# A change to a kernel

A Trainium2 kernel in raw Bass. Each change is traced through the code before it is run; then its result is given, and at the end why.

## The inputs

The reference program's inputs, by name, type and shape:

~~~text
L0_attn_x: float32 [8, 1024, 256]
L0_attn_Wq: float32 [256, 128]
L0_attn_Wk: float32 [256, 128]
L0_attn_Wv: float32 [256, 256]
L0_attn_Wg: float32 [256, 256]
L0_attn_Wgk1: float32 [256, 16]
L0_attn_Wgk2: float32 [16, 128]
L0_attn_bgk2: float32 [128]
L0_attn_Wout: float32 [256, 256]
L0_attn_rms_w: float32 [64]
L0_ffn_ln1_w: float32 [256]
L0_ffn_ln2_w: float32 [256]
L0_ffn_wq: float32 [256, 256]
L0_ffn_wk: float32 [256, 256]
L0_ffn_wv: float32 [256, 256]
L0_ffn_wo: float32 [256, 256]
L0_ffn_gate_w: float32 [8, 256]
L0_ffn_w1: float32 [8, 512, 256]
L0_ffn_w2: float32 [8, 256, 512]
L0_ffn_w3: float32 [8, 512, 256]
~~~

## The kernel

This version passes the check below. Parts that the changes do not touch are left out, as marked.

~~~python
from contextlib import ExitStack
import concourse.bass as bass
from concourse import mybir
def stage_semaphore(nc, stage, name):
    sem = nc.alloc_semaphore(name)
    stage.semaphores.append(sem)
    return sem
class Stage(ExitStack):
    def __init__(self, nc):
        super().__init__()
        self.nc, self.semaphores = nc, []
    def __exit__(self, *error):
# ... lines 13 to 17 left out
def gla_and_projections(nc, ctx, x, Wq, Wk, Wv, Wg, Wgk1, Wgk2, bgk2, Wout, rms_w,
                        ln1_w, wq, wk, wv, x1_d, norm, qk_d, v_d, pair0, n_batches=8):
    P, D, T = 128, 256, 4
# ... lines 21 to 27 left out
    def sb(name, shape, dt=f32):
        return ctx.enter_context(nc.sbuf_tensor("a_" + name, shape, dt))
# ... lines 30 to 54 left out
    S = sb("S", [P, NC + 1, DV])
# ... lines 56 to 71 left out
    names = ("w_in", "consts0", "consts", "filled", "zero", "wT_ps", "wT_hi", "wT_done", "gk_ps", "gk1T_done", "raw_done", "front_hi", "front_done",
             "x_in0", "x_in1", "x_in2", "st_done", "mv_done", "rstd_eps", "rstd_done", "xn_done", "xT_ps", "xT_done", "xTl_done",
# ... lines 74 to 87 left out
    def _(sp):
# ... lines 89 to 120 left out
        def load_first_pair():
# ... lines 122 to 125 left out
            for h in range(2):
                for tile, parts in zip((pair0.qst, pair0.kst), pair0.rows(0, qk_d, h)):
                    for j, src in enumerate(parts):
# ... lines 129 to 143 left out
    def _(act):
        A = nc.scalar
        def input(f):
            if not 0 <= f < N:
                return
            act.wait_ge(s["xT_ps"], f + 1)
            A.copy(xT[:], p_f[:, 0:2]).then_inc(s["xT_done"], 1)
# ... lines 151 to 155 left out
        def outputs(h):
            if not 0 <= h < N:
                return
            A.copy(o_s[:].rearrange("p t d -> p (t d)"), p_g[:, 0:2].rearrange("p a c -> p (a c)")).then_inc(s["o_s_done"], 1)
# ... lines 160 to 168 left out
        def q_k(f):
# ... lines 170 to 172 left out
            A.copy(q_s[:], p_f[:, 0, :]).then_inc(s["q_done"], 1)
            act.wait_ge(s["k_ps"], f + 1)
            A.copy(k_s[:], p_f[:, 1, :]).then_inc(s["k_done"], 1)
        def values_and_gate(f, tiles):
            if not 0 <= f < N:
                return
            for t in tiles:
                act.wait_ge(s["vg_ps"], f * T + (t + 1))
                A.copy(V[:, t], p_f[:, VG_BANK[t], 0:D])
                A.activation(G[f % 2][:, t], p_f[:, VG_BANK[t], D:2 * D], ACT.Silu).then_inc(s["vg_taken"], 1)
# ... lines 183 to 196 left out
        def keys(f):
# ... lines 198 to 200 left out
            A.copy(khat[:], p_f[:, 3].rearrange("p (t c) -> p t c", t=T)).then_inc(s["khat_done"], 1)
# ... lines 202 to 207 left out
        def states(f, part):
# ... lines 209 to 213 left out
            for h in range(H):
                last = A.copy(Sbd[h * DK:(h + 1) * DK, 8 * part:8 * part + 8, h * DV:(h + 1) * DV], S[h * DK:(h + 1) * DK, 8 * part:8 * part + 8, :])
            last.then_inc(s["Sbd_done"], 1)
        def rounded(h, j):
# ... lines 218 to 222 left out
            A.copy(hi[:, j], p_g[:, j]).then_inc(s["hi_done"], 1)
        def values(h, pair):
# ... lines 225 to 229 left out
            for t in (2 * pair, 2 * pair + 1):
                last = A.copy(v_s[:, :, t, :].rearrange("p a (h e) -> p a h e", h=2)[:, :, :, 0:16],
# ... lines 232 to 253 left out
    def _(dve):
        V_ = nc.vector
# ... lines 256 to 272 left out
        def normalise(f):
# ... lines 274 to 276 left out
            for t in range(T):
                last = V_.tensor_scalar(xn[:, t], xin[:, f % 3, t], mv[:, t, 0:1], rstd[:, t:t + 1], ALU.subtract, ALU.mult)
            last.then_inc(s["xn_done"], 1)
        def input_low(f):
            if not 0 <= f < N:
                return
            dve.wait_ge(s["xT_done"], f + 1)
# ... lines 284 to 294 left out
        def outputs(h):
# ... lines 296 to 300 left out
            V_.tensor_tensor(ov, ov, rs[:].rearrange("p (a o) -> p a o", o=1).to_broadcast([P, T * H, DV]), ALU.mult).then_inc(s["on_done"], 1)
            dve.wait_ge(s["on_done"], h + 1)
            dve.wait_ge(s["vg_taken"], h * T + T)
            V_.tensor_tensor(o_s[:], o_s[:], G[h % 2][:], ALU.mult).then_inc(s["og_done"], 1)
        def gates(f):
# ... lines 306 to 311 left out
            V_.tensor_scalar(zm[:], zm[:], 1.0 / 16.0, -3.0, ALU.mult, ALU.max).then_inc(s["g1"], 1)
        def running_sums(f):
# ... lines 314 to 316 left out
            V_.tensor_tensor_scan(cum[:], keep[:], zm[:], 0.0, ALU.mult, ALU.add).then_inc(s["cum_done"], 1)
# ... lines 318 to 338 left out
        def decayed(f):
# ... lines 340 to 344 left out
            V_.tensor_tensor(kt[:], k_s[:], e_out[:], ALU.mult)
            V_.tensor_tensor(qt[:], q_s[:], e_in[:], ALU.mult).then_inc(s["qtkt"], 1)
        def attention_input(h):
# ... lines 348 to 350 left out
            for t in range(T):
                last = V_.tensor_scalar(xr[:, t], x1[:, t], mvb[:, t, 0:1], roots[:, 1, t:t + 1], ALU.subtract, ALU.mult)
# ... lines 353 to 361 left out
        def attention_input_low(h):
            if not 0 <= h < N:
                return
            for k in range(2):
                dve.wait_ge(s["xrT_done"], 2 * h + (k + 1))
                V_.scalar_tensor_tensor(xrTl[:, k], p_g[:, 2 + k], ln1w_s[:, k:k + 1], xrT[:, k].bitcast(f32), ALU.mult, ALU.subtract).then_inc(s["xrTl_done"], 1)
        def layer_norm(h):
# ... lines 369 to 372 left out
            V_.scalar_tensor_tensor(norm[:, h * T:(h + 1) * T, 1], mvb[:, :, 0], -1.0, roots[:, 0], ALU.mult, ALU.mult)
        def states(f):
# ... lines 375 to 385 left out
            for c in range(NC):
# ... lines 387 to 390 left out
                V_.scalar_tensor_tensor(S[:, c + 1], S[:, c], decay[:, c:c + 1], p_f[:, c % 4, (c // 4) * DV:(c // 4 + 1) * DV],
                                        ALU.mult, ALU.add).then_inc(s["S_step"], 1)
        def rests(h, parts):
            if not 0 <= h < N:
                return
            for j in parts:
# ... lines 397 to 435 left out
    def _(pool):
# ... lines 437 to 460 left out
        def key_tails(f):
# ... lines 462 to 465 left out
            g.tensor_tensor(kh[:], k_s[:], e_tail[:], ALU.mult).then_inc(s["kh_done"], 1)
        def input_roots(h):
# ... lines 468 to 470 left out
            g.tensor_scalar(roots[:, 1], mvb[:, :, 1], 1.0 + EPS, EPS * EPS, ALU.mult, ALU.add)
# ... lines 472 to 475 left out
        def queries(f):
# ... lines 477 to 480 left out
            g.tensor_tensor(qh[:], q_s[:], e_cum[:], ALU.mult).then_inc(s["qh_done"], 1)
# ... lines 482 to 496 left out
    def _(pe):
        mm, tr = nc.tensor.matmul, nc.tensor.transpose
# ... lines 499 to 510 left out
        for k in range(2):
            last = mm(p_g[:, 3, k * P:(k + 1) * P], Wgk1T[:, k * P:(k + 1) * P], Wgk2_s[:], start=True, stop=True)
        last.then_inc(s["gk_ps"], 1)
        pe.wait_ge(s["front_done"], 1)
        def product(out, wide, x, w, low_ready=None):
            terms = [(0, 0, 0), (0, 0, 1), (0, 1, 0), (0, 1, 1), (1, 0, 0), (1, 0, 1)]
            for i, (px, pw, k) in enumerate(terms):
                if i == 4 and low_ready:
                    pe.wait_ge(*low_ready)
                a, b = (x(px, k), w(pw, k)) if wide else (w(pw, k), x(px, k))
                last = mm(out, a, b, start=(i == 0), stop=(i == 5))
            return last
# ... lines 523 to 528 left out
        def input_transposes(f):
            if not 0 <= f < N:
                return
            pe.wait_ge(s["xn_done"], f + 1)
            if f > 0:
                pe.wait_ge(s["S_step"], f * NC)
            transposes(p_f[:, 0:2], xn, s["xT_ps"])
        def projection(f, name, bank, done):
            if not 0 <= f < N:
                return
            if name == "z":
                pe.wait_ge(s["xT_done"], f + 1)
            else:
                pe.wait_ge(s["xTl_done"], f + 1)
            product(p_f[:, bank, :], False, lambda part, k: (xT, xTl)[part][:, k, :], lambda part, k: W_f[part][:, k, COLUMNS[name]],
                    (s["xTl_done"], f + 1) if name == "z" else None).then_inc(s[done], 1)
        def values_and_gate(f, t):
# ... lines 546 to 549 left out
            product(p_f[:, VG_BANK[t], :], True, lambda part, k: (xT, xTl)[part][:, k, t * P:(t + 1) * P],
# ... lines 551 to 559 left out
        def scores(f):
# ... lines 561 to 565 left out
            for t in range(T):
                at = slice(t * P, (t + 1) * P)
                for h in range(H):
                    rows = slice(h * DK, (h + 1) * DK)
                    last = mm(p_f[:, h, at], kt[rows, at], qt[rows, at], start=True, stop=True)
                    if t == T - 1:
                        last.then_inc(s["AT_ps"], 1)
        def increments(f):
            if not 0 <= f < N:
                return
            for c in range(4):
                pe.wait_ge(s["AT_done"], f * T + (c + 1))
                for t in range(T):
                    for h in range(H):
                        rows = slice(c * C, (c + 1) * C)
                        last = mm(p_f[h * DK:(h + 1) * DK, c, t * DV:(t + 1) * DV], khat[rows, t, h * DK:(h + 1) * DK],
                                  V[rows, t, h * DV:(h + 1) * DV], start=True, stop=True)
            last.then_inc(s["inc_ps"], 1)
        def outputs(h, tiles):
# ... lines 585 to 590 left out
            for t in tiles:
                bank, at = t // 2, (t % 2) * D
                for c in range(4):
                    mm(p_g[c * C:(c + 1) * C, bank, at:at + D], qh[:, t * P + c * C:t * P + (c + 1) * C], Sbd[:, t * 4 + c, :],
                       start=True, stop=False, skip_group_check=True)
                for g in range(H):
                    last = mm(p_g[:, bank, at + g * DV:at + (g + 1) * DV], AT[:, g, t * P:(t + 1) * P], V[:, t, g * DV:(g + 1) * DV],
# ... lines 598 to 607 left out
        def output_projection(h):
# ... lines 609 to 611 left out
            for t in range(T):
                bank, at = t // 2, (t % 2) * D
                for k in range(2):
                    last = mm(p_g[:, bank, at:at + D], ogT[:, k, t * P:(t + 1) * P], Wout_s[:, k, :], start=(k == 0), stop=(k == 1))
# ... lines 616 to 621 left out
        def attention_projection(h, j):
# ... lines 623 to 626 left out
            product(p_g[:, j, :], False, lambda part, k: (xrT, xrTl)[part][:, k, :],
                    lambda part, k: wT[part][:, j // 2, k, (j % 2) * P:(j % 2 + 1) * P],
                    (s["xrTl_done"], 2 * h + 2) if j == 0 else None).then_inc(s["qk2_ps"], 1)
        def values(h, pair):
# ... lines 631 to 633 left out
            for t in (2 * pair, 2 * pair + 1):
                at = (t % 2) * D
                last = product(p_g[:, 2 + pair, at:at + D], True, lambda part, k: (xrT, xrTl)[part][:, k, t * P:(t + 1) * P],
                               lambda part, k: wT[part][:, 2, k, :])
            last.then_inc(s["v2_ps"], 1)
        for n in bodies:
# ... lines 640 to 658 left out
            input_transposes(n + 2)
class FirstPair:
# ... lines 661 to 665 left out
    def rows(pair, qk_d, h):
        q_rows = qk_d.rearrange("w c (g r) t -> g w c r t", r=32)
        return [[q_rows[pair, w, c, 16 * h:16 * h + 16, :] for c in parts] for w, parts in ((0, (0, 1, 0)), (1, (0, 0, 1)))]
def softmax_attention(nc, ctx, qk_d, v_d, o_d, rd_d, x1_d, wo, gate_w, ln2_w, pair0, ahead, n_batches=8):
    P, N, KT = 128, 1024, 8
    R = 64
# ... lines 672 to 680 left out
    def sb(name, shape, dt=f32):
        return ctx.enter_context(nc.sbuf_tensor("b_" + name, shape, dt))
# ... lines 683 to 723 left out
    def _(sp):
# ... lines 725 to 760 left out
        def body(pair, i, r, more1, more, more3):
# ... lines 762 to 790 left out
    def _(act):
# ... lines 792 to 794 left out
        def evacuate(n, half):
            act.wait_ge(s["pv_done"], n * KT + 2)
            act.wait_ge(s["o_free"], n + 1)
            nc.scalar.copy(oT[half][:], p_o[:]).then_inc(s["oT_done"], 1)
        negated(0, 0, EB - 1)
        def body(pair, i, r, more1, more, more3):
            for e in range(4 * KT):
# ... lines 802 to 807 left out
                if e == 4:
                    evacuate(pair, r % 2)
# ... lines 810 to 812 left out
        evacuate(PAIRS, 0)
    @block.gpsimd
    def _(pool):
# ... lines 816 to 840 left out
        def body(pair, i, r, more1, more, more3):
# ... lines 842 to 844 left out
            if more:
                split(pair + 2, r % 2)
            if more1:
                pool.wait_ge(s["o_stored"], pair * 16 + 16)
                pool.sem_inc(s["o_free"], 1)
        pairs(pool, body)
    @block.vector
    def _(dve):
        V_ = nc.vector
        dve.sem_inc(s["pv_done"], 1)
        dve.sem_inc(s["e_done"], 2)
        dve.sem_inc(s["m_red"], 2)
        dve.sem_inc(s["o_free"], 3)
        dve.sem_inc(s["hl_done"], 1)
# ... lines 859 to 881 left out
    def _(pe):
        mm, tr = nc.tensor.matmul, nc.tensor.transpose
        def max_half(pair, r, half):
# ... lines 885 to 888 left out
            mm(p_m[j % 2][:, kh * 512:(kh + 1) * 512], qst[r][rows(h), qt * P:(qt + 1) * P], kst[r][rows(h), kh * 512:(kh + 1) * 512], start=True, stop=True).then_inc(s["m_ps"], 1)
# ... lines 890 to 899 left out
        def values(step, part):
# ... lines 901 to 906 left out
            for h in range(2):
                for a in range(2):
                    last = mm(p_o[32 * (2 * h + a):32 * (2 * h + a) + 32, at:at + 256], vst[step // KT % RING][:, step % KT, h, :],
# ... lines 910 to 922 left out
        for part in range(2):
            for g in range(4):
                mm(p_o[32 * g:32 * g + 32, part * 256:part * 256 + 256], vst[RING - 1][:, 0, 0, :], probs[BUFS - 2][:, 0:256], start=(part == 0), stop=False, skip_group_check=True)
        def body(pair, i, r, more1, more, more3):
            pe.wait_ge(s[f"m_in{r}"], i * 32 + 32)
            def scores(e):
                kt, h, a, u = e // 4, e % 4 // 2, e % 2, slot(e) if more1 else e
                pe.wait_ge(s["e_done"], pair * SLOTS + (u + 1))
                mm(p_e[u % EB][:], kst[r][rows(h), kt * P:(kt + 1) * P], qst[r][rows(h), a * 512:(a + 1) * 512], start=True, stop=True).then_inc(s["e_ps"], 1)
# ... lines 932 to 957 left out
class ProjectionTiles:
    def __init__(self, nc, ctx, ident):
        P, D, HT = 128, 256, 512
        f32, f32r = mybir.dt.float32, mybir.dt.float32r
        def sb(name, shape, dt=f32):
            return ctx.enter_context(nc.sbuf_tensor("c_" + name, shape, dt))
# ... lines 964 to 973 left out
def output_projection_and_gate(nc, ctx, ahead, o_d, rd_d, x1_d, norm, out_d, xg_d, ones_r, lower_r, slots, counts, w1, w3, w2, raw, n_batches=8):
    P, D, T, NE = 128, 256, 4, 8
# ... lines 976 to 979 left out
    def sb(name, shape, dt=f32):
        return ctx.enter_context(nc.sbuf_tensor("c_" + name, shape, dt))
# ... lines 982 to 991 left out
    NT = 2 * n_batches * T
# ... lines 993 to 996 left out
    expert_i, expert = sb("expert_i", [P, NE], i32), sb("expert", [P, NE])
# ... lines 998 to 1005 left out
    names = ("lower_done", "iota_done", "start_done", "raw_in", "chosen_done", "hot_done", "cum_done", "slot_ps", "where_done", "slot_done", "wT_ps", "wT_done", "in0", "in1", "sums_in", "sums_rec", "sums_hi", "sums_done", "sums_out", "rd_ps",  "oin0", "oin1", "rd0", "rd1", "in_free", "oT_done", "h_ps", "h_done", "y_done", "ms_done", "ms_eps",
             "r_done", "xg_done", "base_done", "st0", "st1", "xg_st0", "xg_st1", "xg_st2", "xgT_ps", "xgT_done", "lg_ps", "lg_done", "top_done", "tidx_done",
             "diff_done", "ed_done", "den_done", "rec_done", "share_done")
# ... lines 1009 to 1017 left out
    def _(sp):
# ... lines 1019 to 1037 left out
        for j, src in enumerate((w1[0].rearrange("(a p) d -> p a d", p=P), w3[0].rearrange("(a p) d -> p a d", p=P), w2[0].rearrange("(a p) i -> p a i", p=P))):
# ... lines 1039 to 1057 left out
    def _(act):
# ... lines 1059 to 1065 left out
        def store_rows(n):
            act.wait_ge(s["xg_done"], n + 1)
            act.wait_ge(s["share_done"], n + 1)
# ... lines 1069 to 1072 left out
        def layer_input(n, half, b):
# ... lines 1074 to 1077 left out
            i.then_inc(s["y_done"], 1)
# ... lines 1079 to 1082 left out
        def body(n, half, b, b_next, before, after):
# ... lines 1084 to 1089 left out
            act.wait_ge(s["h_done"], 2 * n1)
# ... lines 1091 to 1108 left out
    def _(dve):
        V_ = nc.vector
        for n, c in (("in_free", 2), ("ms_done", 1)):
            dve.sem_inc(s[n], c)
        def normalised(n, half, b, before):
# ... lines 1114 to 1118 left out
            V_.tensor_tensor(oT[half][:], oin[half][:], p1[:], ALU.mult).then_inc(s["oT_done"], 1)
# ... lines 1120 to 1146 left out
        def count(n):
# ... lines 1148 to 1153 left out
            V_.tensor_tensor(hot[r][:, :, 1:], chosen[:].rearrange("p t (k o) -> p o (t k)", o=1).to_broadcast([P, NE, C]),
                             expert[:].rearrange("p (e o) -> p e o", o=1).to_broadcast([P, NE, C]), ALU.is_equal).then_inc(s["hot_done"], 1)
            dve.wait_ge(s["hot_done"], 2 * n + 2)
            V_.tensor_tensor_scan(cum[r][:].rearrange("p e c -> p (e c)"), within[:].rearrange("p e c -> p (e c)"), hot[r][:].bitcast(f32).rearrange("p e c -> p (e c)"), 0.0, ALU.mult, ALU.add).then_inc(s["cum_done"], 1)
# ... lines 1158 to 1162 left out
        def place(n):
            r = n % 2
            dve.wait_ge(s["slot_ps"], n + 1)
            V_.tensor_tensor(where[:], p5[:], hot[r][:, :, 1:].bitcast(f32), ALU.mult).then_inc(s["where_done"], 1)
            dve.wait_ge(s["where_done"], n + 1)
            V_.reduce_sum(slots[:, n * C:(n + 1) * C], where[:].rearrange("p e c -> p c e"), AX.X).then_inc(s["slot_done"], 1)
        def shares(n):
# ... lines 1170 to 1174 left out
            V_.tensor_tensor(xg[n % 3][:, :, D + 1], ed[:], xg[n % 3][:, :, D], ALU.mult).then_inc(s["share_done"], 1)
# ... lines 1176 to 1178 left out
        V_.tensor_copy(expert[:], expert_i[:]).then_inc(s["start_done"], 1)
        dve.wait_ge(s["start_done"], 1)
        V_.tensor_scalar(hot[0][:, :, 0], expert[:], float(REGION // P), None, ALU.mult).then_inc(s["start_done"], 1)
        dve.sem_inc(s["hot_done"], 1)
        def body(n, half, b, b_next, before, after):
# ... lines 1184 to 1187 left out
            dve.wait_ge(s["y_done"], n1)
            if before:
                dve.wait_ge(s["xg_done"], n)
            for a in range(2):
                V_.tensor_tensor(h[:, 2 * a:2 * a + 2], p2[:, a].rearrange("p (e c) -> p e c", e=2), y[:, 2 * a:2 * a + 2], ALU.add).then_inc(s["h_done"], 1)
            dve.wait_ge(s["h_done"], 2 * n1)
# ... lines 1194 to 1197 left out
            dve.sem_inc(s["in_free"], 1)
# ... lines 1199 to 1202 left out
            if before:
                count(n - 1)
# ... lines 1205 to 1208 left out
            for t in range(T):
                i = V_.tensor_scalar(xg[n % 3][:, t, 0:D], h[:, t], r_s[:, t:t + 1], None, ALU.mult)
# ... lines 1211 to 1214 left out
        count(N - 1)
# ... lines 1216 to 1218 left out
    def _(pe):
        mm, tr = nc.tensor.matmul, nc.tensor.transpose
        def spread(n, half, b):
# ... lines 1222 to 1225 left out
            for k in range(2):
                i = mm(p1[:, k, :], heads[:, k], rd[half][:], start=True, stop=True)
# ... lines 1228 to 1242 left out
        def router(n):
            pe.wait_ge(s["xgT_done"], n + 1)
            for t in range(T):
                for k in range(2):
                    i = mm(p4[:, t, :], xgT[:, k, t * P:(t + 1) * P], gwT[:, k, :], start=(k == 0), stop=(k == 1))
            i.then_inc(s["lg_ps"], 1)
        def places(n):
# ... lines 1250 to 1253 left out
            mm(p5[:], ones_r[:], cum[r][:, :, 0:C], start=True, stop=False)
            mm(p5[:], lower_r[:], hot[r][:, :, 1:], start=False, stop=True).then_inc(s["slot_ps"], 1)
        def body(n, half, b, b_next, before, after):
            n1 = n + 1
            pe.wait_ge(s["oT_done"], n1)
            for t in range(T):
                if before and t % 2 == 0:
                    pe.wait_ge(s["h_done"], 2 * n - 1 + t // 2)
                for k in range(2):
                    i = mm(p2[:, t // 2, (t % 2) * D:(t % 2 + 1) * D], oT[half][:, k, t * P:(t + 1) * P], woT[:, k, :], start=(k == 0), stop=(k == 1))
# ... lines 1264 to 1277 left out
def invert_places_and_transpose_weights(nc, ctx, ident, ones_r, lower_r, slots, counts, raw, token_of, pick, expert_of, w1, w3, w2, up_hi, up_lo, w2T, NT, TILES):
    P, D, I, NE = 128, 256, 512, 8
# ... lines 1280 to 1283 left out
    def sb(name, shape, dt=f32):
        return ctx.enter_context(nc.sbuf_tensor("r_" + name, shape, dt))
    ones = sb("ones", [P, P])
    less = sb("less", [P, P], mybir.dt.float32r)
    WIDE = max(P, TILES)
    RING = 16
    lo_tiles, hi_tiles = sb("lo_tiles", [P, RING, P]), sb("hi_tiles", [P, RING, WIDE])
    is_lo, is_hi = [lo_tiles[:, r] for r in range(RING)], [hi_tiles[:, r, 0:TILES] for r in range(RING)]
    spare = [hi_tiles[:, r].bitcast(i32) for r in range(8, 14)]
    iota_i, iota = spare[0], sb("iota", [P, WIDE])
    lanes_i, early_i, early = sb("lanes_i", [P, TILES], i32), sb("early_i", [P, 2], i32), sb("early", [P, 2])
    which, chose, other, rank = sb("which", [P, 4, NE]), sb("chose", [P, 2, NE]), sb("other", [P, 2, NE], mybir.dt.float32r), sb("rank", [P, 2, NE])
    lone, own, end_of = sb("lone", [P, NE]), sb("own", [P, NE]), sb("end_of", [P, 1])
    past, ex = sb("past", [P, TILES], mybir.dt.bfloat16), sb("ex", [P, TILES])
    ones_b = sb("ones_b", [NE, P], mybir.dt.bfloat16)
    is_pad = [sb(f"is_pad{r}", [P, 2, P], mybir.dt.bfloat16) for r in range(2)]
    is_first = [sb(f"is_first{r}", [P, TILES], mybir.dt.bfloat16) for r in range(2)]
    first_i, none_i, pad_i = sb("first_i", [P, TILES], i32), sb("none_i", [P, TILES], i32), sb("pad_i", [P, TILES], i32)
    valid, empty_i, inv_i, choice_i, before_i = sb("valid", [P, TILES]), sb("empty_i", [P, TILES], i32), sb("inv_i", [P, TILES], i32), sb("choice_i", [P, TILES], i32), sb("before_i", [P, TILES], i32)
# ... lines 1303 to 1307 left out
    first, first_sum = lo_tiles[:, 8:16].rearrange("p r (c e) -> p (r c) e", e=NE), sb("first_sum", [P, C2])
    p_s = ctx.enter_context(nc.psum_tensor("r_p_s", [P, 512], f32))
    p_n, p_rank, p_ex, p_pad = p_s[:, 0:NE], p_s[:, 16:32].rearrange("p (j e) -> p j e", j=2), p_s[:, 32:32 + TILES], p_s[:, 256:256 + TILES]
    p_inv = ctx.enter_context(nc.psum_tensor("r_p_inv", [P, TILES], f32))
# ... lines 1312 to 1316 left out
    def _(sp):
        for e in range(1, NE):
            for j, src in enumerate((w1[e].rearrange("(a p) d -> p a d", p=P), w3[e].rearrange("(a p) d -> p a d", p=P), w2[e].rearrange("(a p) i -> p a i", p=P))):
# ... lines 1320 to 1322 left out
    def _(act):
        for e in range(NE):
            for j in range(6):
                act.wait_ge(s[f"wT_ps{j}"], e + 1)
                if j < 4:
                    nc.scalar.copy(up_hi[:, e, j // 2, j % 2], p_w[j][:]).then_inc(s[f"hi_done{j}"], 1)
                else:
                    nc.scalar.copy(w2T[:, e, 2 * j - 8:2 * j - 6].rearrange("p a n -> p (a n)"), p_w[j][:]).then_inc(s[f"free{j}"], 1)
            for j in range(4):
                act.wait_ge(s[f"rest_ps{j}"], e + 1)
                nc.scalar.copy(up_lo[:, e, j // 2, j % 2], p_w[j][:]).then_inc(s[f"free{j}"], 1)
    @block.gpsimd
    def _(pool):
# ... lines 1336 to 1338 left out
        g.iota(lanes_i[:], [[0, TILES]], base=0, channel_multiplier=1)
# ... lines 1340 to 1342 left out
    def _(dve):
        V_ = nc.vector
# ... lines 1345 to 1353 left out
        V_.tensor_scalar(less[:], ident[:], -1.0, None, ALU.mult).then_inc(s["less_done"], 1)
# ... lines 1355 to 1373 left out
        then(V_.tensor_tensor_scan(end[:], ones[:, 0:NE], tiles[:], 0.0, ALU.mult, ALU.add))
        then(V_.tensor_tensor(begin[:], end[:], tiles[:], ALU.subtract))
        then(V_.tensor_tensor(first[:], of[:].rearrange("p (c o) -> p c o", o=1).to_broadcast([P, C2, NE]), iota[:, 0:NE].rearrange("p (o e) -> p o e", o=1).to_broadcast([P, C2, NE]), ALU.is_equal))
        then(V_.tensor_tensor(first[:], first[:], begin[:].rearrange("p (o e) -> p o e", o=1).to_broadcast([P, C2, NE]), ALU.mult))
        then(V_.reduce_sum(first_sum[:], first[:], AX.X))
# ... lines 1379 to 1382 left out
        V_.tensor_scalar(other[:], chose[:], -1.0, 1.0, ALU.mult, ALU.add).then_inc(s["other_done"], 1)
        then(V_.tensor_tensor(own[:], end[:], ident[:, 0:NE], ALU.mult))
        then(V_.reduce_sum(end_of[:], own[:], AX.X))
        V_.tensor_scalar(past[:], iota[:, 0:TILES], end_of[:, 0:1], None, ALU.is_ge).then_inc(s["past_done"], 1)
        def column(c):
# ... lines 1388 to 1391 left out
            V_.tensor_scalar(is_hi[r][:], iota[:, 0:TILES], hi[:, c:c + 1], val[:, c:c + 1], ALU.is_equal, ALU.mult).then_inc(s["hot"], 1)
        def ranks():
            dve.wait_ge(s["other_done"], 1)
            dve.wait_ge(s["ex_ps"], 1)
            then(V_.scalar_tensor_tensor(rank[:], p_rank, 1.0, other[:].bitcast(f32), ALU.add, ALU.mult))
            then(V_.tensor_scalar(rank[:], rank[:], -1.0, None, ALU.add))
            then(V_.tensor_scalar(lone[:], tiles[:], 0.0, 4.0 * TILES, ALU.is_equal, ALU.mult))
            then(V_.tensor_tensor(lone[:], lone[:], begin[:], ALU.add))
        def experts_of_tiles():
            then(V_.tensor_copy(ex[:], p_ex))
            V_.tensor_scalar(expert_of[:, 1:TILES + 1], ex[0:1, :], float(NE - 1), None, ALU.min)
            V_.tensor_scalar(none_i[:], ex[:], float(NE), None, ALU.is_ge)
            V_.tensor_tensor(first_i[:, 1:TILES], ex[:, 1:TILES], ex[:, 0:TILES - 1], ALU.not_equal)
        def pads(e):
# ... lines 1406 to 1408 left out
            V_.tensor_scalar(is_first[r][:], iota[:, 0:TILES], lone[:, e:e + 1], None, ALU.is_equal)
            for j in range(2):
                last = V_.tensor_scalar(is_pad[r][:, j], iota[:, 0:P], rank[:, j, e:e + 1], early[:, j:j + 1], ALU.is_equal, ALU.mult)
# ... lines 1412 to 1425 left out
        dve.wait_ge(s["inv_ps"], C2)
        V_.tensor_scalar(valid[:], p_inv[:], 0.0, None, ALU.is_gt)
        V_.tensor_scalar(empty_i[:], p_inv[:], 0.0, None, ALU.is_equal)
        then(V_.tensor_scalar(inv_i[:], p_inv[:], -1.0, 0.0, ALU.add, ALU.max))
        V_.tensor_scalar(choice_i[:], inv_i[:], 1, None, ALU.bitwise_and)
        then(V_.tensor_scalar(token_of[:], inv_i[:], 1, None, ALU.arith_shift_right))
        then(V_.tensor_copy(before_i[:, 1:TILES], token_of[:, 0:TILES - 1]))
        then(V_.copy_predicated(before_i[:], first_i[:], pad_i[:]))
        then(V_.copy_predicated(before_i[:], none_i[:], lanes_i[:]))
        V_.copy_predicated(token_of[:], empty_i[:], before_i[:])
        then(V_.tensor_tensor(pick[:, :, 1], choice_i[:], valid[:], ALU.mult))
        then(V_.tensor_tensor(pick[:, :, 0], valid[:], pick[:, :, 1], ALU.subtract))
    @block.tensor
    def _(pe):
        mm, tr = nc.tensor.matmul, nc.tensor.transpose
        pe.wait_ge(s["ones_done"], 1)
        mm(p_n, ones[:], counts[:], start=True, stop=True).then_inc(s["n_ps"], 1)
        def column(c):
            pe.wait_ge(s["hot"], c + 1)
            mm(p_inv[:], is_lo[c % RING][:], is_hi[c % RING][:], start=(c == 0), stop=(c == C2 - 1), skip_group_check=True).then_inc(s["inv_ps"], 1)
        def transposes(e, j):
            if e > 0:
                pe.wait_ge(s[f"raw_in{j}"], e * 16)
            for half in range(2):
                b = 2 * j + half
                if e > 0:
                    pe.wait_ge(s[f"free{b}"], e)
                for i in range(4):
                    if j < 2:
                        src = raw[j][:].rearrange("p (a d) -> p a d", a=4)[:, i, half * P:(half + 1) * P]
                    else:
                        src = raw[j][:].rearrange("p (a i) -> p a i", a=2)[:, i % 2, (2 * half + i // 2) * P:(2 * half + i // 2 + 1) * P]
                    if j < 2:
                        last = mm(p_w[b][:, i * P:(i + 1) * P], src, ident[:], start=(i == 0), stop=False, is_transpose=True, skip_group_check=True)
                    else:
                        last = tr(p_w[b][:, i * P:(i + 1) * P], src, ident[:])
                last.then_inc(s[f"wT_ps{b}"], 1)
        def rest(e, b):
            pe.wait_ge(s[f"hi_done{b}"], e + 1)
            mm(p_w[b][:], less[:], up_hi[:, e, b // 2, b % 2], start=False, stop=True, skip_group_check=True).then_inc(s[f"rest_ps{b}"], 1)
        def pads(e):
            pe.wait_ge(s["pads"], e + 1)
            for j in range(2):
                last = mm(p_pad, is_pad[e % 2][:, j], is_first[e % 2][:], start=(e == 0 and j == 0), stop=(e == NE - 1 and j == 1), skip_group_check=True)
            last.then_inc(s["pad_ps"], 1)
        per = C2 // NE
        pe.wait_ge(s["less_done"], 1)
        for e in range(NE):
            for j in range(3):
                transposes(e, j)
            for b in range(4):
                rest(e, b)
            if e == 0:
                pe.wait_ge(s["other_done"], 1)
                mm(p_rank, lower_r[:], other[:], start=True, stop=False, skip_group_check=True)
                mm(p_rank[:, 1], ones_r[:], other[:, 0], start=False, stop=True, skip_group_check=True)
                pe.wait_ge(s["past_done"], 1)
                mm(p_ex, ones_b[:], past[0:NE, :], start=True, stop=True).then_inc(s["ex_ps"], 1)
            if e > 0:
                pads(e - 1)
            if e == NE - 1:
                pads(e)
            for i in range(per):
                column(e * per + i)
def experts(nc, ctx, ident, xg_d, up_hi, up_lo, w2T, ln2_w, token_of, pick, expert_of, out_d, TILES):
    P, D, I, NE = 128, 256, 512, 8
    f32, f32r, i32 = mybir.dt.float32, mybir.dt.float32r, mybir.dt.int32
    ALU, ACT = mybir.AluOpType, mybir.ActivationFunctionType
    def sb(name, shape, dt=f32):
        return ctx.enter_context(nc.sbuf_tensor("d_" + name, shape, dt))
    ln2 = sb("ln2", [P, 2])
    tok, to = [sb(f"tok{r}", [P, 1], i32) for r in range(4)], [sb(f"to{r}", [P, 1], i32) for r in range(2)]
    xs = [sb(f"xs{r}", [P, D + 2]) for r in range(4)]
    part, share = [sb(f"part{r}", [P, 2]) for r in range(4)], [sb(f"share{r}", [P, 1]) for r in range(4)]
    xh, xl = [sb(f"xh{r}", [P, 2, P], f32r) for r in range(2)], [sb(f"xl{r}", [P, 2, P], f32r) for r in range(2)]
    act_s, h = [sb(f"act{r}", [P, I]) for r in range(2)], [sb(f"h{r}", [P, I]) for r in range(2)]
    hT = [sb(f"hT{r}", [P, 4, P]) for r in range(2)]
    y = [sb(f"y{r}", [P, D]) for r in range(2)]
    p_x = ctx.enter_context(nc.psum_tensor("d_p_x", [P, 4, P], f32))
    p_up = [ctx.enter_context(nc.psum_tensor(f"d_p_up{r}", [P, 2, I], f32)) for r in range(2)]
# ... lines 1506 to 1512 stand in the diff
    def _(sp):
        with nc.allow_non_contiguous_dma("256 weights, once"):
            sp.dma_start(ln2[:], ln2_w.rearrange("(k p) -> p k", p=P)).then_inc(s["ln_in"], 16)
    @block.gpsimd
# ... lines 1517 to 1524 stand in the diff
            r = q % 2
            g.tensor_copy(to[r][:], token_of[:, bass.ds(m, 1)]).then_inc(s["to_done"], 1)
            pool.wait_ge(s["to_done"], m + 1)
# ... lines 1528 to 1571 stand in the diff
            for k in range(2):
                last = V_.tensor_scalar(xh[r][:, k], p_x[:, k], ln2[:, k:k + 1], None, ALU.mult)
            last.then_inc(s["xh_done"], 1)
            dve.wait_ge(s["xh_done"], m + 1)
            for k in range(2):
                last = V_.scalar_tensor_tensor(xl[r][:, k], p_x[:, k], ln2[:, k:k + 1], xh[r][:, k].bitcast(f32), ALU.mult, ALU.subtract)
            last.then_inc(s["xT_done"], 1)
        def shared(m, q):
# ... lines 1580 to 1624 stand in the diff
                last = tr(p_h[:, k, :], h[r][:, k * P:(k + 1) * P], ident[:])
# ... lines 1626 to 1655 stand in the diff
    NT = B * N // P
    NE = gate_w.shape[0]
    TILES = 2 * NT + NE
    f32, i32 = mybir.dt.float32, mybir.dt.int32
    flat = x.rearrange("b n d -> (b n) d")
    x1_d = nc.dram_tensor("x1_d", (B * N, D), f32).ap()
    qk_d = nc.dram_tensor("qk_d", (2, 2, B * D, N), f32).ap()
    v_d = nc.dram_tensor("v_d", (B, 8, P, N // P, 64), f32).ap()
    o_d = nc.dram_tensor("o_d", (B, 8, P, N // 2), f32).ap()
    rd_d = nc.dram_tensor("rd_d", (2, B, 2, 16, N // 2), f32).ap()
    xg_d = nc.dram_tensor("xg_d", (B * N, D + 2), f32).ap()
    out_d = out.rearrange("b n d -> (b n) d")
    with ExitStack() as ctx:
        def sb(name, shape, dt=f32):
            return ctx.enter_context(nc.sbuf_tensor(name, shape, dt))
        norm = sb("norm", [P, NT, 2])
        counts, ident = sb("counts", [P, NE]), sb("ident", [P, P])
        ones_r, lower_r = sb("ones_r", [P, P], mybir.dt.float32r), sb("lower_r", [P, P], mybir.dt.float32r)
        token_of, pick = sb("token_of", [P, TILES], i32), sb("pick", [P, TILES, 2])
        expert_of = sb("expert_of", [1, TILES + 1], i32)
        first = ExitStack()
        pair0 = FirstPair(nc, first)
        with Stage(nc) as stage:
            gla_and_projections(nc, stage, flat, Wq, Wk, Wv, Wg, Wgk1, Wgk2, bgk2, Wout, rms_w,
                                ln1_w, wq, wk, wv, x1_d, norm, qk_d, v_d, pair0, B)
        raw = [sb(f"raw{j}", [P, 1024]) for j in range(3)]
        slots = sb("slots", [P, 2 * NT])
        with ExitStack() as tiles:
            ahead = ProjectionTiles(nc, tiles, ident)
            with Stage(nc) as stage:
                softmax_attention(nc, stage, qk_d, v_d, o_d, rd_d, x1_d, wo, gate_w, ln2_w, pair0, ahead, B)
            first.close()
            with Stage(nc) as stage:
                output_projection_and_gate(nc, stage, ahead, o_d, rd_d, x1_d, norm, out_d, xg_d, ones_r, lower_r, slots, counts, w1, w3, w2, raw, B)
        with ExitStack() as weights:
            I = w1.shape[1]
            up_hi, up_lo = (weights.enter_context(nc.sbuf_tensor(n, [P, NE, 2, D // P, I], mybir.dt.float32r)) for n in ("up_hi", "up_lo"))
            w2T = weights.enter_context(nc.sbuf_tensor("w2T", [P, NE, I // P, D], f32))
            with Stage(nc) as stage:
                invert_places_and_transpose_weights(nc, stage, ident, ones_r, lower_r, slots, counts, raw, token_of, pick, expert_of, w1, w3, w2, up_hi, up_lo, w2T, NT, TILES)
            with Stage(nc) as stage:
                experts(nc, stage, ident, xg_d, up_hi, up_lo, w2T, ln2_w, token_of, pick, expert_of, out_d, TILES)
_INS = ["L0_attn_x", "L0_attn_Wq", "L0_attn_Wk", "L0_attn_Wv", "L0_attn_Wg", "L0_attn_Wgk1", "L0_attn_Wgk2",
        "L0_attn_bgk2", "L0_attn_Wout", "L0_attn_rms_w", "L0_ffn_ln1_w", "L0_ffn_ln2_w", "L0_ffn_wq", "L0_ffn_wk",
        "L0_ffn_wv", "L0_ffn_wo", "L0_ffn_gate_w", "L0_ffn_w1", "L0_ffn_w2", "L0_ffn_w3"]
_OUTS = [((8, 1024, 256), "float32")]
def kernel(**inputs):
    import numpy as _np
    import concourse.bacc as _bacc
    from concourse import mybir as _mybir
    from concourse.bass_utils import run_bass_kernel_spmd as _run
    nc = _bacc.Bacc("TRN2", target_bir_lowering=False, num_devices=1)
    arrays, args = {}, []
    for name in _INS:
        a = _np.ascontiguousarray(inputs[name])
        arrays[f"in_{name}_dram"] = a
        args.append(nc.dram_tensor(f"in_{name}_dram", a.shape, _mybir.dt.from_np(a.dtype), kind="ExternalInput").ap())
    for i, (shape, dtype) in enumerate(_OUTS):
        dt = _mybir.dt.from_np(_np.dtype(dtype))
        args.append(nc.dram_tensor(f"out_{i}_dram", shape, dt, kind="ExternalOutput").ap())
    layer_kernel(nc, *args)
    r = _run(nc, [arrays], core_ids=[0])
    got = tuple(r.results[0][f"out_{i}_dram"] for i in range(len(_OUTS)))
    return got[0]
~~~

## The check

Each version is built for the chip and then run in the instruction-level simulator with its race detector on. The run must end, and the outputs must be finite and agree with the reference within bounds. A version can fail by a data race, a semaphore race, a deadlock, NaN or inf, wrong values, a read of memory that it has not written, or a refusal by the build. The simulator fills memory that was never written with NaN and refuses most reads of bytes that still belong to an earlier tile.

## Change 1, to the kernel above

~~~diff
--- before.py
+++ after.py
@@ -1506,7 +1506,7 @@
     p_h = ctx.enter_context(nc.psum_tensor("d_p_h", [P, 4, P], f32))
     p_y = ctx.enter_context(nc.psum_tensor("d_p_y", [P, 512], f32))
     names = ("tok_done", "turn", "part_done", "share_done", *(f"x_in{r}" for r in range(4)), "xT_ps", "xh_done", "xT_done",
-             "ln_in", "up_ps", "act_done", "h_done", "hT_ps", "hT_done", "y_ps", "y_done", "to_done", "y_out0", "y_out1", "y_free", "start")
+             "ln_in", "up_ps", "act_done", "h_done", "hT_ps", "hT_done", "y_ps", "y_done", "to_done", "y_out0", "y_out1", "y_free")
     s = {n: stage_semaphore(nc, ctx, "d_" + n) for n in names}
     block = ctx.enter_context(nc.Block())
     @block.sync
@@ -1517,8 +1517,10 @@
     def _(pool):
         g = nc.gpsimd
         def gather(m, r):
+            pool.wait_ge(s["xT_ps"], m - 3)
+            pool.wait_ge(s["share_done"], m - 3)
             g.tensor_copy(tok[r][:], token_of[:, bass.ds(m, 1)]).then_inc(s["tok_done"], 1)
-            pool.wait_ge(s["tok_done"], m - 2)
+            pool.wait_ge(s["tok_done"], m - 3)
             pool.sem_inc(s["turn"], 1)
             g.indirect_dma_start(xs[r][:], None, xg_d, bass.IndirectOffsetOnAxis(ap=tok[r][:, 0:1], axis=0)).then_inc(s[f"x_in{r}"], 16)
         def scatter(m, q, i, previous):
@@ -1528,44 +1530,45 @@
             if previous:
                 pool.wait_ge(s[f"y_out{1 - r}"], i * 32 + (0, 16, 16, 32)[q])
                 pool.sem_inc(s["y_free"], 1)
-            pool.wait_ge(s["y_done"], m + 3)
+            pool.wait_ge(s["y_done"], m + 1)
             pool.sem_inc(s["turn"], 1)
             g.indirect_dma_start(out_d, bass.IndirectOffsetOnAxis(ap=to[r][:, 0:1], axis=0), y[r][:], None, compute_op=ALU.add).then_inc(s[f"y_out{r}"], 16)
-        for m in range(3):
+        for m in range(4):
             g.indirect_dma_start(xs[m][:], None, xg_d, bass.IndirectOffsetOnAxis(ap=token_of[:, m:m + 1], axis=0)).then_inc(s[f"x_in{m}"], 16)
-        def round(i, first, last):
+        for m in (4, 5):
+            gather(m, m % 4)
+        def round(i, first, gathers):
             for q in range(4):
                 m = i * 4 + q
-                if not last or q == 0:
-                    if not first or q > 0:
-                        pool.wait_ge(s["xT_ps"], m)
-                        pool.wait_ge(s["share_done"], m)
-                    gather(m + 3, (q + 3) % 4)
+                if q < gathers:
+                    gather(m + 6, (q + 2) % 4)
                 scatter(m, q, i, not first or q > 0)
-        round(0, True, False)
-        with pool.Fori(1, TILES // 4 - 1) as i:
-            round(i, False, False)
-        round(TILES // 4 - 1, False, True)
+        round(0, True, 4)
+        with pool.Fori(1, TILES // 4 - 2) as i:
+            round(i, False, 4)
+        round(TILES // 4 - 2, False, 2)
+        round(TILES // 4 - 1, False, 0)
         pool.wait_ge(s["y_out1"], 16 * TILES // 2)
     @block.scalar
     def _(act):
+        def activated(m, r):
+            act.wait_ge(s["up_ps"], 2 * m + 1)
+            nc.scalar.activation(act_s[r][:], p_up[r][:, 0], ACT.Silu).then_inc(s["act_done"], 1)
         def transposed(m, r):
             act.wait_ge(s["hT_ps"], m + 1)
-            nc.scalar.copy(hT[1 - r][:], p_h[:]).then_inc(s["hT_done"], 1)
-        with act.Fori(0, TILES // 2) as i:
+            nc.scalar.copy(hT[r][:], p_h[:]).then_inc(s["hT_done"], 1)
+        activated(0, 0)
+        activated(1, 1)
+        transposed(0, 0)
+        with act.Fori(1, TILES // 2) as i:
             for r in (0, 1):
-                m = i * 2 + r
-                act.wait_ge(s["up_ps"], 2 * m + 1)
-                nc.scalar.activation(act_s[r][:], p_up[r][:, 0], ACT.Silu).then_inc(s["act_done"], 1)
-                transposed(m, r)
-        transposed(TILES, 0)
+                activated(i * 2 + r, r)
+                transposed(i * 2 + (r - 1), 1 - r)
+        transposed(TILES - 1, 1)
     @block.vector
     def _(dve):
         V_ = nc.vector
-        V_.memset(share[3][:], 0.0)
-        V_.memset(h[1][:], 0.0).then_inc(s["start"], 1)
-        for n, c in (("y_free", 3), ("y_done", 1), ("h_done", 1)):
-            dve.sem_inc(s[n], c)
+        dve.sem_inc(s["y_free"], 3)
         dve.wait_ge(s["ln_in"], 16)
         def scaled(m, r):
             dve.wait_ge(s["xT_ps"], m + 1)
@@ -1580,45 +1583,52 @@
             V_.tensor_tensor(part[q][:], xs[q][:, D:D + 2], pick[:, bass.ds(m, 1), :].rearrange("p o k -> p (o k)"), ALU.mult).then_inc(s["part_done"], 1)
             dve.wait_ge(s["part_done"], m + 1)
             V_.tensor_tensor(share[q][:], part[q][:, 0:1], part[q][:, 1:2], ALU.add).then_inc(s["share_done"], 1)
-        def evacuate(m, q):
-            r = q % 2
-            dve.wait_ge(s["y_ps"], m + 1)
-            dve.wait_ge(s["y_free"], m + 1)
-            V_.tensor_scalar(y[1 - r][:], p_y[:, 0:D], share[(q + 3) % 4][:, 0:1], None, ALU.mult).then_inc(s["y_done"], 1)
-        scaled(0, 0)
-        shared(0, 0)
-        def tile(m, q, more):
-            r = q % 2
-            if more:
-                scaled(m + 1, 1 - r)
-                shared(m + 1, (q + 1) % 4)
-            dve.wait_ge(s["share_done"], m + 1)
+        def product(m, r):
             dve.wait_ge(s["act_done"], m + 1)
             dve.wait_ge(s["up_ps"], 2 * m + 2)
             V_.tensor_tensor(h[r][:], act_s[r][:], p_up[r][:, 1], ALU.mult).then_inc(s["h_done"], 1)
-            evacuate(m, q)
-        with dve.Fori(0, TILES // 4 - 1) as i:
+        def evacuate(m, q):
+            dve.wait_ge(s["y_ps"], m + 1)
+            dve.wait_ge(s["y_free"], m + 2)
+            dve.wait_ge(s["share_done"], m + 1)
+            V_.tensor_scalar(y[q % 2][:], p_y[:, 0:D], share[q][:, 0:1], None, ALU.mult).then_inc(s["y_done"], 1)
+        for m in (0, 1):
+            scaled(m, m)
+            shared(m, m)
+        def round(i, first, more):
             for q in range(4):
-                tile(i * 4 + q, q, True)
-        for q in range(4):
-            tile(TILES - 4 + q, q, q < 3)
-        evacuate(TILES, 0)
+                m = i * 4 + q
+                product(m, q % 2)
+                if not first or q > 1:
+                    evacuate(m - 2, (q + 2) % 4)
+                if q < more:
+                    scaled(m + 2, q % 2)
+                    shared(m + 2, (q + 2) % 4)
+        round(0, True, 4)
+        with dve.Fori(1, TILES // 4 - 1) as i:
+            round(i, False, 4)
+        round(TILES // 4 - 1, False, 2)
+        for m in (TILES - 2, TILES - 1):
+            evacuate(m, m % 4)
     @block.tensor
     def _(pe):
         mm, tr = nc.tensor.matmul, nc.tensor.transpose
-        pe.wait_ge(s["start"], 1)
         def expert(m):
             return pe.value_load(expert_of[0:1, bass.ds(m + 1, 1)], min_val=0, max_val=NE - 1)
-        def input_transposes(q, count):
+        def input_transposes(m, q, count):
             pe.wait_ge(s[f"x_in{q}"], count)
+            if m is not None:
+                pe.wait_ge(s["xT_done"], m)
             for k in range(2):
                 last = tr(p_x[:, k, :], xs[q][:, k * P:(k + 1) * P], ident[:])
             last.then_inc(s["xT_ps"], 1)
-        def up(m, r, u, e):
+        def up(m, r, e):
+            pe.wait_ge(s["xT_done"], m + 1)
             parts = [(xh, up_hi, 0), (xh, up_lo, 0), (xl, up_hi, 0), (xh, up_hi, 1), (xh, up_lo, 1), (xl, up_hi, 1)]
-            for j, (x, w, k) in enumerate(parts):
-                last = mm(p_up[r][:, u], x[r][:, k], w[:, bass.ds(e, 1), u, k, :].rearrange("p o n -> p (o n)"), start=(j == 0), stop=(j == 5))
-            last.then_inc(s["up_ps"], 1)
+            for u in range(2):
+                for j, (x, w, k) in enumerate(parts):
+                    last = mm(p_up[r][:, u], x[r][:, k], w[:, bass.ds(e, 1), u, k, :].rearrange("p o n -> p (o n)"), start=(j == 0), stop=(j == 5))
+                last.then_inc(s["up_ps"], 1)
         def inner_transposes(m, r):
             pe.wait_ge(s["h_done"], m + 1)
             for k in range(4):
@@ -1626,30 +1636,36 @@
             last.then_inc(s["hT_ps"], 1)
         def down(m, r, e):
             pe.wait_ge(s["hT_done"], m + 1)
-            pe.wait_ge(s["y_done"], m + 1)
+            pe.wait_ge(s["y_done"], m)
             for k in range(4):
                 last = mm(p_y[:, 0:D], hT[r][:, k], w2T[:, bass.ds(e, 1), k, :].rearrange("p o n -> p (o n)"), start=(k == 0), stop=(k == 3))
             last.then_inc(s["y_ps"], 1)
-        input_transposes(0, 16)
-        def round(i, last):
-            e_before = expert(i * 8 - 1)
+        input_transposes(None, 0, 16)
+        input_transposes(1, 1, 16)
+        def round(i, first, more):
+            if not first:
+                e2, e1 = expert(i * 8 - 2), expert(i * 8 - 1)
             for q in range(8):
                 m = i * 8 + q
                 r = q % 2
                 e = expert(m)
-                pe.wait_ge(s["xT_done"], m + 1)
-                up(m, r, 0, e)
-                inner_transposes(m, 1 - r)
-                if not last or q < 7:
-                    input_transposes((q + 1) % 4, i * 32 + 16 * ((q + 1) // 4 + 1))
-                up(m, r, 1, e)
-                down(m, 1 - r, e_before)
-                e_before = e
-        with pe.Fori(0, TILES // 8 - 1) as i:
-            round(i, False)
-        round(TILES // 8 - 1, True)
-        inner_transposes(TILES, 1)
-        down(TILES, 1, expert(TILES - 1))
+                up(m, r, e)
+                if not first or q > 1:
+                    down(m - 2, r, e2)
+                if not first or q > 0:
+                    inner_transposes(m - 1, 1 - r)
+                if q < more:
+                    input_transposes(m + 2, (q + 2) % 4, i * 32 + 16 * ((q + 2) // 4 + 1))
+                e2, e1 = (e1 if not first or q > 0 else None), e
+        round(0, True, 8)
+        with pe.Fori(1, TILES // 8 - 1) as i:
+            round(i, False, 8)
+        round(TILES // 8 - 1, False, 6)
+        e1 = expert(TILES - 1)
+        e2 = expert(TILES - 2)
+        inner_transposes(TILES - 1, 1)
+        down(TILES - 2, 0, e2)
+        down(TILES - 1, 1, e1)
 def layer_kernel(nc, x, Wq, Wk, Wv, Wg, Wgk1, Wgk2, bgk2, Wout, rms_w, ln1_w, ln2_w, wq, wk, wv, wo, gate_w, w1, w2, w3, out):
     B, N, D = x.shape
     P = 128
~~~

### Trace

1. The hunks in order, with TILES = 2·64 + 8 = 136:
- Names: `start` leaves the semaphore list.
- Pool: the gathers run six tiles ahead through four `xs` slots. `gather` takes its own waits on `xT_ps` and `share_done`, and `tok_done` is waited to m - 3. `scatter` waits `y_done` to m + 1. The rounds are split 0, 1..31, 32, 33.
- Activation: `activated(m)` now runs one tile ahead of `transposed(m - 1)`; `act_s[r]`, `hT[r]`, `p_h`.
- Vector: the memsets and the seeds of `y_done` and `h_done` go. `product(m)`, `evacuate(m - 2)`, `scaled(m + 2)`, `shared(m + 2)`.
- Tensor: `up`, `down(m - 2)`, `inner_transposes(m - 1)`, `input_transposes(m + 2)`, and a new tail; `p_x`, `p_up`, `p_h`, `p_y`.

2. Name `start`. Both users, the memset's `then_inc` and `pe.wait_ge(s["start"], 1)`, are removed. The memsets fed dummy tile -1 (`h[1]`, `share[3]`). The new `inner_transposes` first runs for tile 0 after `product(0)`, and the first `evacuate` is tile 0 with `share[0]` written by `shared(0, 0)`. Nothing reads unwritten bytes here.

3. Gathers. `gather(4, 0)` waits `xT_ps` >= 1 and `share_done` >= 1, so tile 0 has left `xs[0]` on both readers. Its copy makes `tok_done` 1, and the wait is 4 - 3 = 1. For m = 6 in round 0, the waits are 3, met by `input_transposes(2)` and `shared(2)`. The slot is (0 + 2) % 4 = 2 = 6 % 4. Is `tok[r]` overwritten under a gather in flight? `gather(8)` waits `xT_ps` >= 5. The transposes of tile 4 waited for `x_in0` at 32, so that DMA had landed. Rounds 0 to 31 reach tile 133, and round 32 gathers 134 and 135. All 136 are covered.

4. Counts of `x_in`. Tensor q = 7 of round 0 handles tile 9, slot 1, count 16·(9 // 4 + 1) = 48, the third use of slot 1 (1, 5, 9). In round 1, q = 0 is tile 10, slot 2: 32 + 16 = 48, the third use (2, 6, 10). The last round has q < 6, ending at tile 135: slot 3, 16·32 + 16·2 = 544 = 34·16. The counts agree.

5. Outputs. `y_free` starts at 3 and stands at 3 + j after the prefix of `scatter(j)`, which waited for scatter j - 1. `evacuate(m)` needs m + 2, hence j = m - 1, so scatter m - 2 has released `y[m % 2]`. For m = 0 and 1 the needs 2 and 3 are met by the seed. `scatter(m)` needs `y_done` m + 1, which is exactly `evacuate(m)` without the seed. `p_y` is protected by `y_done` >= m in `down(m)`.

6. `p_x`, `xh`, `xl`. `input_transposes(m + 2)` waits `xT_done` >= m + 2, so `scaled(m + 1)` has read `p_x`. `scaled(m + 2)` stands after `product(m)`, which waited `up_ps` >= 2m + 2, so `up(m)` has read `xh[r]` and `xl[r]`. Both close.

7. `p_up`, `act_s`, `h`. Before `up(m)` the tensor queue has passed `inner_transposes(m - 2)`, which waited `h_done` >= m - 1. `product(m - 2)` itself waited for its activation, so both halves of `p_up[r]` are free. `activated(m)` follows `up_ps` 2m + 1, so `act_s[r]` is free as well. `product(m)` follows `up(m)`, issued after `inner_transposes(m - 2)`; the Trainium skill's TensorE page says matmuls complete in program order, so `h[r]` is free.

8. Shares. At tile m the vector queue reads `share[(q + 2) % 4]` in `evacuate(m - 2)`, then rewrites that slot in `shared(m + 2)`. Between them stand `scaled`, with its wait on `xh_done`, and the wait on `part_done`. Those increments come from later vector instructions, and the queue is strict FIFO. No overlap appears.

9. Deadlock. `gather(m + 6)` precedes `scatter(m)` on Pool. It needs `xT_ps` and `share_done` at m + 3, from tensor and vector iteration m. `evacuate(m)` comes at iteration m + 2 and asks Pool only for the prefix of `scatter(m - 1)`. That needs `gather(m + 5)`, whose inputs come from iteration m - 1. No cycle is found. On the scalar queue, `activated(m)` precedes `transposed(m - 1)`, matching `up(m)` before `inner_transposes(m - 1)`.

10. `p_h` in the steady state. `inner_transposes(m)` overwrites what `transposed(m - 1)` reads. Its own wait is only `h_done` >= m + 1. In iteration m + 1 the order is `up(m + 1)`, `down(m - 1)`, `inner_transposes(m)`, and `down(m - 1)` waits `hT_done` >= m. For m = 1, `down(0)` waits `hT_done` >= 1 before `inner_transposes(1)`. For m = 60, `down(59)` waits for 60. In the loop, `down` supplies the missing order.

11. Does that hold in the tail? Iteration 135 issues `up(135)`, `down(133)` with `hT_done` >= 134, and `inner_transposes(134)`, raising `hT_ps` to 135. Then the printed tail is:
`inner_transposes(TILES - 1, 1)`
`down(TILES - 2, 0, e2)`
Here the inner transposes come before `down(134)`, whose wait is `hT_done` >= 135. Thus `inner_transposes(135)` has only `h_done` >= 136 in front of it.

12. Can `h_done` 136 imply the copy of tile 134? It comes from `product(135)`, which waits `act_done` >= 136 and `up_ps` >= 272. On the scalar queue, i = 67, r = 1 issues `activated(135, 1)` and only then `transposed(134, 0)`. So `act_done` 136 comes before the copy. `up_ps` 272 comes before `inner_transposes(134)` even starts. The earlier vector work, `evacuate(132)`, needs only `y_ps` 133. No path covers `transposed(134)`.

13. The collision in time. `product(135)` can finish while the tensor queue is in `down(133)` and `inner_transposes(134)`. When `hT_ps` reaches 135, ScalarE starts `copy(hT[0][:], p_h[:])`, and TensorE can at once write tile 135 into `p_h`. `p_h` is 4·128·4 = 2048 bytes per partition, one bank, with the same addresses. The Trainium skill's PSUM page says a TensorE write beside a ScalarE read in one bank and quadrant raises a collision. The two value loads in the tail create no wait on ScalarE.

14. Weighing. Slots, counts and the steady pipeline close. The unordered pair of `inner_transposes(135)` and `transposed(134)` does not: the ordering is absent on every schedule, and overlap is likely. Corrupted `hT[0]` values would be a consequence of the same fault. The forecast is a data race on `p_h` in the tail.

Verdict before the run: it fails with a data race (chance of passing: 4 in 100).

### Result

The version failed with a data race.

~~~text
PsumBankConflict: PSUM bank conflict (core 0): Activation READ(d_p_h) and the earlier PE WRITE(d_p_h) both use PSUM bank 5, partitions 0-31, and nothing orders them: the earlier instruction is PE instruction #15906 and engine Activation is only synchronized with PE instructions through #15902.
Prior Instruction I-36022 :  PE Matmult out=[dt.float32@d_p_h_set+384:[[512, 128], [1, 128]]] in=[dt.float32@ident_set:[[128, 128], [1, 128]], dt.float32@d_h1_set+384:[[512, 128], [1, 128]]] start_tensor_calc=True stop_tensor_calc=True is_transpose=True tile_size=(128, 128) tile_position=(0, 0)  update:S[d_hT_ps]++1
Current Instruction I-33457 : ACT TensorCopy wait:S[d_hT_ps]>=R[Activation_tmp_33448] out=[dt.float32@d_hT0_set:[[512, 128], [1, 512]]] in=[dt.float32@d_p_h_set:[[512, 128], [1, 512]]]  update:S[d_hT_done]++1
~~~

## Trying a fix

Steps 10 to 12 found it. The Activation read is `transposed(134)`, writing `d_hT0`; PE #15906 is `inner_transposes(135)`'s last transpose, from `d_h1`, past the synchronized #15902. The tail must place `down(134)`, with its `hT_done` wait, first, as the loop does.

~~~diff
--- before.py
+++ after.py
@@ -1664,6 +1664,6 @@
         e1 = expert(TILES - 1)
         e2 = expert(TILES - 2)
+        down(TILES - 2, 0, e2)
         inner_transposes(TILES - 1, 1)
-        down(TILES - 2, 0, e2)
         down(TILES - 1, 1, e1)
 def layer_kernel(nc, x, Wq, Wk, Wv, Wg, Wgk1, Wgk2, bgk2, Wout, rms_w, ln1_w, ln2_w, wq, wk, wv, wo, gate_w, w1, w2, w3, out):
~~~

`down(134)` waits for `hT_done` 135, so the copy of tile 134 ends before `p_h` is rewritten. That copy needs `hT_ps` 135 and `act_done` work already reachable, and `y_done` 134 needs only `down(133)`, so no cycle appears. `hT[1]` is rewritten after `down(133)`. The loads keep their order and every count stays the same. The remaining risk is a later fault in the last scatters or in the output values. Chance of passing: 94 in 100.

The patched version passed the check.

The run confirms that the swap orders the two `p_h` accesses and that no later fault stops the check; the patched version was not run on a chip. The sentence before the run that `y_done` 134 needs only `down(133)` is too narrow: `evacuate(133)` also waits for `y_free` at 135 and `share_done` at 134, and stands behind `product(135)` on the vector queue. None of these needs `inner_transposes(135)`, so the swap still closes no cycle. The patch cures the fault and keeps the change. It gives up issuing `inner_transposes(135)` ahead of `down(134)`, so those transposes now also stand behind `y_done` 134. A bare wait for `hT_done` at 135 before them would be another place to mend.

## Why change 1 failed

The deciding rule comes from the message and the Trainium skill's PSUM page: a TensorE write and a ScalarE read in one bank and quadrant must be ordered. That page reports a hardware error and mostly wrong read data when they overlap. A chip would therefore be exposed (not run); tile 135 could also overwrite tile 134's values before they are copied.

Before the change, each `inner_transposes` was followed by a `down` that waited for its copy, in the tail too: `down(TILES - 1, ...)` at the end of the last round stood before `inner_transposes(TILES, 1)`.

The trace in hindsight. The forecast was right and by the real cause. Steps 11 and 12 decided it, and step 10 had already found what protects the loop. One clause of step 12 is too narrow: `evacuate(132)` needs not only `y_ps` 133 but also `y_free` 134 and `share_done` 133. Neither of these depends on `transposed(134)`, so the step's conclusion stands. The clean run of the patched version settles, for the simulator, the doubts closed in steps 3 to 9: the `xs` slots, `y_free`, `p_x`, the shares and the absence of a deadlock. The wrong values named in step 14 as a consequence were not observed, because the check stopped at the race.

To carry over. When a software-pipelined loop is unrolled into a tail, compare the tail's issue order with the loop's and, for each single-buffered PSUM tile, find the wait that covers its last reader; here it sat inside `down`, which the tail moved behind the next write.
